# A change to a kernel

A Trainium2 kernel in raw Bass. Each change is traced through the code before it is run; then its result is given, and at the end why.

## The inputs

From the reference program:

~~~python
kernel_name = 'mk_early_fusion_d1_tok_img1024_r4_a6e3a4'
~~~

The reference program's inputs, by name, type and shape:

~~~text
x: float32 [32, 3, 96, 96]
txt: float32 [32, 77, 256]
L0_tok_W: float32 [256, 768]
L0_tok_b: float32 [256]
L0_tok_cls_token: float32 [1, 1, 256]
L0_tok_pos_enc: float32 [1, 37, 256]
L0_attn_Wq: float32 [256, 1024]
L0_attn_Wk: float32 [256, 1024]
L0_attn_Wv: float32 [256, 1024]
L0_attn_Wo: float32 [1024, 256]
L0_ffn_router_w: float32 [256, 8]
L0_ffn_router_b: float32 [8]
L0_ffn_w1: float32 [8, 256, 1024]
L0_ffn_b1: float32 [8, 1024]
L0_ffn_w2: float32 [8, 1024, 256]
L0_ffn_b2: float32 [8, 256]
~~~

## The kernel

This version passes the check below. Parts that the changes do not touch are left out, as marked.

~~~python
from contextlib import ExitStack
import concourse.bass as bass
from concourse import mybir
F32 = mybir.dt.float32
F32R = mybir.dt.float32r
BF16 = mybir.dt.bfloat16
I32 = mybir.dt.int32
ALU = mybir.AluOpType
ACT = mybir.ActivationFunctionType
AX = mybir.AxisListType
B, CH, IMG = 32, 3, 96
PX = 16
NPS = IMG // PX
NP = NPS * NPS
TXT = 77
T = 1 + NP + TXT
D = 256
H, DK = 16, 64
HD = H * DK
E, HID = 8, 1024
TOPK = 2
CAP = -(-B * T * 5 // (4 * E))
EPS = 1e-5
SCALE = DK ** -0.5
NEG = -3.0e38
OUT_OF_RANGE = 16384.0
GB = 4
G = B // GB
GT = GB * T
KC = D // 128
HP = H // 2
PAIRS = HP * GB // 2
PR = CH * PX
HPX = PX // 2
ROW = 272
GATE0, ID = D, D + E
CT = CAP // T
MC = HID // 128
SPLIT_N = (288, CAP - 288)
FIRST_TILES = SPLIT_N[0] // T
SLOT_PARTS = ((0, 3), (3, CT - 3))
XJOBS = [(k, part) for part in SLOT_PARTS for k in range(KC)]
EB = 8
AHEAD = 2
ROUTE_PARTS = (2, 5, 5, 6, 5, 5)
ROUTE_STEPS = sum(ROUTE_PARTS)
CONSTS, SMALL = 9, 64
PIX_ROWS = 16 * CH * GB // 2
TOKENS = 16 * 4
assert CAP == CT * T and GT <= 512 and IMG == NPS * PX
def build(nc, x, txt, tokW, tok_b, cls_token, pos_enc, Wq, Wk, Wv, Wo,
          router_w, router_b, w1, b1, w2, b2, out, slots):
    ctx = ExitStack()
    with ctx:
        def sem(name):
            return ctx.enter_context(nc.semaphore(name))
        base_addr = -(-nc.sbuf_base // 32) * 32
        used = [base_addr]
        def place(name, shape, dt=F32):
            size = 2 if dt == BF16 else 4
            for n in shape[1:]:
                size *= n
            t = nc.alloc_sbuf_tensor_at(name, shape, dt, offset=used[0])
            used[0] += -(-size // 32) * 32
            return t
# ... lines 66 to 72 left out
        mask = place("mask", [T, T])
# ... lines 74 to 89 left out
        xn = place("xn", [T, GB, D])
        hx = place("hx", [T, GB, D])
        h2 = place("h2", [T, GB, D])
        xT_hi = place("xT_hi", [128, KC, GT], F32R)
        xT_lo = place("xT_lo", [128, KC, GT], F32R)
        qT = place("qT", [128, 2, GT])
        kT = place("kT", [128, 2, GB, 2, T])
        vv = place("vv", [T, GB, HD])
        sm = place("sm", [T, 2, 4, T])
        pr = place("pr", [T, 4, 4, T])
        pT = place("pT", [T, 2, 4, T])
        oT_at = used[0]
        oT_hi = place("oT_hi", [128, HP, GT], F32R)
        oT_lo = place("oT_lo", [128, HP, GT], F32R)
        oT_end = used[0]
        x2T = nc.alloc_sbuf_tensor_at("x2T", [128, KC, GT], F32, offset=x2T_at)
        rows = place("rows", [T, GB, ROW])
        mx = place("mx", [T, 2, 4])
# ... lines 108 to 131 left out
        before = place("before", [T, GB + 1, E], BF16)
# ... lines 133 to 163 left out
        def psum(name):
            return ctx.enter_context(nc.psum_tensor(name, [128, 512], F32))
        bank = [psum(f"bank{i}") for i in range(3)]
        score_bank = [psum(f"score_bank{i}") for i in range(2)]
        pT_bank = psum("pT_bank")
        o_bank = [psum(f"o_bank{i}") for i in range(2)]
        ident_zero, ident_done = sem("ident_zero"), sem("ident_done")
        mask_zero, consts_done = sem("mask_zero"), sem("consts_done")
        fill_done, base_zero, key_pad = sem("fill_done"), sem("base_zero"), sem("key_pad")
        tokW_in, b1_in, small_in = sem("tokW_in"), sem("b1_in"), sem("small_in")
        stage_a_in, stage_b_in = sem("stage_a_in"), sem("stage_b_in")
        stage_a_hi, stage_b_hi = sem("stage_a_hi"), sem("stage_b_hi")
        stage_a_lo, stage_b_lo = sem("stage_a_lo"), sem("stage_b_lo")
        rows_in = [sem(f"rows_in{i}") for i in range(2)]
        pix_in, tokens_in = sem("pix_in"), sem("tokens_in")
        embedded, embT_done, packed = sem("embedded"), sem("embT_done"), sem("packed")
        slots_cleared, out_set = sem("slots_cleared"), sem("out_set")
        filled = sem("filled")
        act_drained, dve_drained = sem("act_drained"), sem("dve_drained")
        scores_done, max_done, bias_done = sem("scores_done"), sem("max_done"), sem("bias_done")
        exp_done, recip_done, normed = sem("exp_done"), sem("recip_done"), sem("normed")
        pT_done, pT_copied = sem("pT_done"), sem("pT_copied")
        o_done, o_hi, o_lo = sem("o_done"), sem("o_hi"), sem("o_lo")
        based, first_based, hx_done = sem("based"), sem("first_based"), sem("hx_done")
        stats1, moments1, vareps1, rstd1_done, xn_done = (sem(n) for n in ("stats1", "moments1", "vareps1", "rstd1_done", "xn_done"))
        stats2, moments2, vareps2, rstd2_done, xn2_done = (sem(n) for n in ("stats2", "moments2", "vareps2", "rstd2_done", "xn2_done"))
        routed, lexp_done = sem("routed"), sem("lexp_done")
        dispatched = sem("dispatched")
        waits_passed = sem("waits_passed")
        b2_in, meta_done = sem("b2_in"), sem("meta_done")
        slots_in = [sem(f"slots_in{i}") for i in range(2)]
        w1_hi_done, w1_lo_done, w2_hi_done, w2_lo_done = (sem(n) for n in ("w1_hi_done", "w1_lo_done", "w2_hi_done", "w2_lo_done"))
        w1_in, w2_in = sem("w1_in"), sem("w2_in")
        e_filled, gelu_done, hid_hi_done, hid_done = (sem(n) for n in ("e_filled", "gelu_done", "hid_hi_done", "hid_done"))
        xs_hi, xs_done, y_done, gated, added = (sem(n) for n in ("xs_hi", "xs_done", "y_done", "gated", "added"))
        block = ctx.enter_context(nc.Block())
        START = ([("W", "a")] * 4 + [("B", "d"), ("E", "d")] + [("X", "ad")] * 2
                 + [("V", "a"), ("V", "d")] * GB + [("Q", "d"), ("K", "ad"), ("Q", "d")])
        AT_E, AT_Y, AT_L, AT_X = 1, 8, 12, 13
        V_FIRST = {AT_X + 1: (0,), AT_X + 2: (1, 2), AT_X + 3: (3,)}
        V_SECOND = {PAIRS + 1: (0, 1), PAIRS + 2: (2, 3)}
        STATS2, MOMENTS2, NORM2 = {1: (0, 1), 2: (2, 3)}, 3, {5: (0, 1), 6: (2, 3)}
        STATS1, MOMENTS1, NORM1 = {7: (0, 1), 8: (2, 3)}, 8, {10: (0, 1), 11: (2, 3)}
        AT_PACK = 10
        AT_BASE, AT_RSTD1, AT_RSTD2 = 5, 9, 4
        WO_AT, WO_PARTS = 4, 4
        ROUTE_AT = {AT_L + 3: 1, PAIRS: 2, PAIRS + 1: 3, PAIRS + 2: 4}
        LAST_QK = PAIRS - 3
        def next_qk(n):
            return "KQ"[n % 2], n // 2 + 1 + n % 2
        def body_jobs(first, last):
            jobs = []
            for n in range(PAIRS + 3):
                if n < LAST_QK:
                    jobs.append(next_qk(n) + (("ad", "d")[n % 2],))
                if not last and n == AT_E:
                    jobs.append(("E", 0, "d"))
                if not first and n == AT_Y:
                    jobs += [("Y", 0, "a"), ("Y", 1, "d")]
                if not first and n == AT_L:
                    jobs.append(("L", 0, "d"))
                if not last and n == AT_X:
                    jobs += [("X", 0, "ad"), ("X", 1, "ad")]
                if not last:
                    jobs += [("V", 2 * b, "a") for b in V_FIRST.get(n, ())]
                    jobs += [("V", 2 * b + 1, "d") for b in V_SECOND.get(n, ())]
            if not first:
                jobs.append(("C", 0, "d"))
            jobs += [("O", 0, "d"), ("O", 1, "d")]
            if not last:
                jobs += [("Q", 0, "d"), ("K", 0, "ad"), ("Q", 1, "d")]
            return jobs
        START_JOBS = []
        seen = {}
        for name, by in START:
            START_JOBS.append((name, seen.get(name, 0), by))
            seen[name] = seen.get(name, 0) + 1
        END_JOBS = [("Y", 0, "a"), ("Y", 1, "d"), ("L", 0, "d"), ("C", 0, "d")]
        FIRST, STEADY, LAST = body_jobs(True, False), body_jobs(False, False), body_jobs(False, True)
        def count(jobs, engine=None):
            return sum(1 for j in jobs if engine is None or engine in j[2])
        def before_body(g, engine=None):
            n = count(START_JOBS, engine)
            if isinstance(g, int) and g == 0:
                return n
            n += count(FIRST, engine)
            k = count(STEADY, engine)
            return (g * k) + (n - k)
        def sequence(g):
            if isinstance(g, int) and g == 0:
                return START_JOBS + FIRST, len(START_JOBS)
            own = LAST if isinstance(g, int) and g == G - 1 else STEADY
            prev = START_JOBS + FIRST + STEADY
            return prev + own, len(prev)
        class Jobs:
            def __init__(self, where):
                if isinstance(where, str) and where == "start":
                    self.seq, self.at, self.g = START_JOBS, 0, None
                elif isinstance(where, str):
                    self.seq = START_JOBS + FIRST + STEADY * (G - 2) + LAST + END_JOBS
                    self.at, self.g = len(self.seq) - len(END_JOBS), None
                else:
                    self.seq, self.at = sequence(where)
                    self.g = where
            def index(self, name, k):
                for i in range(self.at, len(self.seq)):
                    if self.seq[i][:2] == (name, k):
                        return i
                raise KeyError((name, k))
            def bank(self, name, k):
                return bank[self.index(name, k) % len(bank)]
            def total(self, i, engine=None):
                own = count(self.seq[self.at:i + 1], engine) if i >= self.at else -count(self.seq[i + 1:self.at], engine)
                if self.g is None:
                    return count(self.seq[:i + 1], engine)
                return before_body(self.g, engine) + own
            def last_before(self, name, k):
                return max(i for i in range(self.at) if self.seq[i][:2] == (name, k))
            def filled(self, name, k):
                return self.total(self.index(name, k))
            def emptied(self, i):
                sems = {"a": act_drained, "d": dve_drained}
                return [(sems[e], self.total(i, e)) for e in self.seq[i][2]]
            def drained(self, name, k):
                return self.emptied(self.index(name, k))
            def bank_free(self, name, k):
                i = self.index(name, k) - len(bank)
                return self.emptied(i) if i >= 0 else []
        NF, NX = 2 * MC, len(XJOBS)
        ebanks = bank + score_bank + [pT_bank] + o_bank
        EXPERT_JOBS = [("S", 0, i) for i in range(NX)]
# ... lines 295 to 299 left out
        def ebank(name, e, k):
            return ebanks[EXPERT_JOBS.index((name, e, k)) % EB]
        def e_count(name, e, k):
            return EXPERT_JOBS.index((name, e, k)) + 1
        def ebank_free(name, e, k):
            i = EXPERT_JOBS.index((name, e, k)) - EB
            if i < 0:
                return []
            was, f, n = EXPERT_JOBS[i]
            return [{"H": (gelu_done, NF * f + n + 1), "S": (xs_done, NX * f + n + 1), "Y": (y_done, CT * f + n + 1)}[was]]
        def pair(g, n):
            return g * PAIRS + n
        def wait_all(eng, waits):
            for s, v in waits:
                eng.wait_ge(s, v)
        def halves(out_ap, a, b, start, stop, pe):
            pe.matmul(out_ap, a[0], b[0], start=start, stop=False)
            pe.matmul(out_ap, a[0], b[1], start=False, stop=False)
            return pe.matmul(out_ap, a[1], b[0], start=False, stop=stop)
        def wait_apart(eng, *waits):
            for s, v in waits:
                eng.wait_ge(s, v)
            if not all(isinstance(v, int) for _, v in waits):
                eng.sem_inc(waits_passed, 1)
        def attention_over(eng):
            eng.wait_ge(dispatched, 16 * TOPK * B)
            eng.wait_ge(out_set, 16 * G)
        @block.sync
        def _(sp):
            def load_pixels(g):
                for b in range(GB):
                    for c in range(CH):
                        src = x[bass.ds(GB * g + b, 1), c].rearrange("b (n r) w -> r (b n) w", r=PX)
                        sp.dma_start(pix[2 * PX * c:2 * PX * (c + 1):2, b, :, :], src).then_inc(rows_in[b // 2], 16)
                flat = pix[:, :, :, :].rearrange("p b n w -> p (b n w)")
                half = GB // 2 * NPS * IMG
                for i in range(2):
                    sp.wait_ge(rows_in[i], PIX_ROWS * (g + 1))
                    end = (i + 1) * half - HPX
                    start = 0 if i == 0 else half - HPX
                    sp.dma_start(flat[1:2 * PR:2, start:end], flat[0:2 * PR:2, start + HPX:end + HPX]).then_inc(pix_in, 16)
            def load_text(g):
                sp.dma_start(hraw[1 + NP:T, :, :], txt[bass.ts(g, GB)].rearrange("b t d -> t b d")).then_inc(tokens_in, 16)
                sp.dma_start(hraw[0:1, :, :], cls_token.broadcast_to([1, GB, D])).then_inc(tokens_in, 16)
            def place_patches():
                for q in range(2):
                    sp.dma_start(hraw[1:1 + NP, q:GB:2, :], emb[q * NP:(q + 1) * NP, :, :]).then_inc(tokens_in, 16)
            def set_out(g):
                sp.dma_start(out[bass.ts(g, GT), :].rearrange("(b t) d -> t b d", t=T), h2[:, :, :]).then_inc(out_set, 16)
            sp.dma_start(tok_raw[:, :, :], tokW.rearrange("(c p) f -> p c f", p=128)).then_inc(tokW_in, 16)
            load_pixels(0)
# ... lines 351 to 356 left out
            load_pixels(1)
            sp.wait_ge(fill_done, 2)
            for e in range(E):
                sp.dma_start(slots[e * CAP:(e + 1) * CAP, :].rearrange("(t p) r -> p t r", p=T), fill[:, :, :]).then_inc(slots_cleared, 16)
# ... lines 361 to 363 left out
            def body(g, first=False, last=False):
# ... lines 365 to 371 left out
                if not first:
                    wait_all(sp, jobs.emptied(jobs.last_before("O", 1)))
                    set_out(g - 1)
                if not last:
# ... lines 376 to 387 left out
            def load_w1(e):
                sp.dma_start(stage_a[:, :].rearrange("p (c n) -> p c n", c=KC), w1[bass.ds(e, 1)].rearrange("e (c p) n -> p (e c) n", p=128)).then_inc(w1_in, 16)
            def load_w2(e):
                sp.dma_start(stage_b[:, :].rearrange("p (c n) -> p c n", c=MC), w2[bass.ds(e, 1)].rearrange("e (c p) n -> p (e c) n", p=128)).then_inc(w2_in, 16)
            def load_slots(e):
                sp.dma_start(xs[e % 2][:, :, :], slots[e * CAP:(e + 1) * CAP, :].rearrange("(t p) r -> p t r", p=T)).then_inc(slots_in[e % 2], 16)
# ... lines 394 to 412 left out
        def _(pool):
            def after(*waits):
                wait_apart(pool, *waits)
            pool.memset(ident[:, :], 0.0).then_inc(ident_zero, 1)
            pool.wait_ge(ident_zero, 1)
            pool.affine_select(out=ident[:, :], in_=ident[:, :], compare_op=ALU.not_equal, fill=1.0, base=0,
                               pattern=[[-1, 128]], channel_multiplier=1).then_inc(ident_done, 1)
            pool.memset(fill[:, :, :], 0.0).then_inc(fill_done, 1)
            pool.memset(base[:, :], 0.0).then_inc(base_zero, 1)
            pool.memset(brow[:, :], 0.0).then_inc(base_zero, 1)
            pool.wait_ge(fill_done, 1)
            pool.iota(fill[:, :, ID:ID + 1], pattern=[[T, CT], [1, 1]], base=B * T, channel_multiplier=1,
                      allow_small_or_imprecise_dtypes=True).then_inc(fill_done, 1)
            pool.memset(mask[:, :], 0.0).then_inc(mask_zero, 1)
            pool.memset(upto[:, :], 1.0).then_inc(mask_zero, 1)
            pool.memset(ones[:, :], 1.0).then_inc(consts_done, 1)
# ... lines 429 to 436 left out
            pool.iota(io8[:, :, :], pattern=[[0, GB], [1, E]], base=-E, channel_multiplier=0,
                      allow_small_or_imprecise_dtypes=True).then_inc(consts_done, 1)
            pool.iota(tokid[:, :], pattern=[[T, GB]], base=0, channel_multiplier=1,
                      allow_small_or_imprecise_dtypes=True).then_inc(consts_done, 1)
            pool.wait_ge(small_in, SMALL)
            pool.tensor_tensor(base[0:1 + NP, :], base[0:1 + NP, :], brow[0:1 + NP, :], ALU.add).then_inc(consts_done, 1)
            def add_base(g, half):
                if half == 0:
                    after((tokens_in, TOKENS * (g + 1)), (consts_done, CONSTS))
                b = slice(2 * half, 2 * half + 2)
                pool.tensor_tensor(hraw[:, b, :], hraw[:, b, :], base[:, None, :].broadcast_to([T, 2, D]), ALU.add).then_inc(based, 1)
            def rstd(k, moments, vareps, done, mv, ve, out_t):
                after((moments, k + 1))
                pool.tensor_scalar(ve[:, :], mv[:, :, 1], EPS, 1.0, ALU.add, ALU.mult).then_inc(vareps, 1)
                after((vareps, k + 1))
                pool.tensor_tensor(out_t[:, :], ve[:, :], neg_half[:, :], ALU.pow).then_inc(done, 1)
            def dispatch(k, i):
                after((routed, ROUTE_STEPS * (k + 1)), (slots_cleared, 16 * (E + 1)))
                b, j = divmod(i, TOPK)
                pool.indirect_dma_start(slots, bass.IndirectOffsetOnAxis(ap=slot[:, j, b:b + 1], axis=0),
                                        rows[:, b, :], None, bounds_check=E * CAP - 1, oob_is_err=False).then_inc(dispatched, 16)
# ... lines 458 to 491 left out
            def add_results(e):
                for t in range(CT):
                    pool.wait_ge(gated, CT * e + t + 1)
                    pool.indirect_dma_start(out, bass.IndirectOffsetOnAxis(ap=dest[e % 2][:, t:t + 1], axis=0),
                                            yout[:, t, :], None, compute_op=ALU.add).then_inc(added, 16)
# ... lines 497 to 501 left out
        def _(act):
            act.dma_start(b1_raw[:, :], b1.rearrange("e (m p) -> (e m) p", p=128)).then_inc(b1_in, 16)
            def drain(jobs, name, k, dst, src, **kw):
                act.wait_ge(filled, jobs.filled(name, k))
                act.activation(dst, src, ACT.Copy, **kw).then_inc(act_drained, 1)
            def drain_x(jobs, k):
                drain(jobs, "X", k, xT_hi[:, k, :], jobs.bank("X", k)[:, 0:GT])
            def drain_k(jobs, c):
                drain(jobs, "K", c, kT[0:DK, c % 2, :, 0, :], jobs.bank("K", c)[0:DK, 0:GT].rearrange("p (b t) -> p b t", b=GB))
            def drain_v(jobs, b):
                drain(jobs, "V", 2 * b, vv[:, b, 0:512], jobs.bank("V", 2 * b)[0:T, :])
            def drain_y(jobs):
                drain(jobs, "Y", 0, x2T[:, 0, :], jobs.bank("Y", 0)[:, 0:GT])
            def pack(g):
                act.wait_ge(pix_in, 32 * (g + 1))
                if not (isinstance(g, int) and g == 0):
                    act.wait_ge(embedded, g)
                act.activation(tok[:, :, :], pix[:, :, :, :].rearrange("p b n w -> p (b n w)").rearrange("p (t j) -> p j t", j=PX)[:, 0:HPX, :],
                               ACT.Copy).then_inc(packed, 1)
# ... lines 521 to 525 left out
            act.dma_start(router_bb[:, :, :], router_b.rearrange("(o b e) -> o b e", o=1, b=1).broadcast_to([T, GB, E])).then_inc(small_in, 16)
            act.wait_ge(base_zero, 2)
            act.dma_start(base[0:1 + NP, :], pos_enc[0, :, :]).then_inc(small_in, 16)
            act.dma_start(brow[1:1 + NP, :], tok_b.rearrange("(o d) -> o d", o=1).broadcast_to([NP, D])).then_inc(small_in, 16)
# ... lines 530 to 537 left out
            act.activation(wqkv_hi[:, :, HD:2 * HD], stage_a[:, :].rearrange("p (c n) -> p c n", c=KC), ACT.Copy).then_inc(stage_a_hi, 1)
            for k in range(KC):
                drain_x(jobs, k)
            pack(1)
            for b in range(GB):
                drain_v(jobs, b)
            act.wait_ge(key_pad, 1)
            drain_k(jobs, 0)
            def router_exp(k):
                act.wait_ge(routed, ROUTE_STEPS * k + ROUTE_PARTS[0])
                act.activation(ex[:, :, :], ls[:, :, :], ACT.Exp).then_inc(lexp_done, 1)
            def body(g, first=False, last=False):
                jobs = Jobs(g)
                for n in range(PAIRS + 3):
                    if 1 <= n <= LAST_QK and n % 2 == 1:
                        drain_k(jobs, n // 2 + 1)
                    if not first and n == AT_Y + 1:
                        drain_y(jobs)
# ... lines 556 to 561 left out
                    if 3 <= n:
                        m = n - 3
                        c, b = m // 2, 2 * (m % 2)
                        if first and m == 0:
                            act.wait_ge(slots_cleared, 16 * (E + 1))
                        act.wait_ge(o_done, pair(g, m + 1))
                        act.activation(oT_hi[:, c, b * T:(b + 2) * T], o_bank[m % 2][:, 0:2 * T], ACT.Copy).then_inc(o_hi, 1)
                    if 2 <= n < PAIRS + 2:
                        m = n - 2
                        act.wait_ge(pT_done, pair(g, m + 1))
                        act.activation(pT[:, m % 2, :, :], pT_bank[0:T, 0:4 * T].rearrange("p (i q) -> p i q", i=4), ACT.Copy).then_inc(pT_copied, 1)
                    if n < PAIRS:
                        act.wait_ge(bias_done, pair(g, n + 1))
                        if not (first and n < 4):
                            act.wait_ge(pT_done, pair(g, n - 3))
                        for i in range(4):
                            a = act.activation(pr[:, n % 4, i, :], sm[:, n % 2, i, :], ACT.Exp, bias=nb[:, n % 2, i:i + 1],
# ... lines 579 to 598 left out
            def split_w1(e, k):
                if k == 0:
                    act.wait_ge(w1_in, 16 * (e + 1))
                c = slice(k % 2 * 512, k % 2 * 512 + 512)
                act.activation(w1_hi[:, k // 2, c], stage_a[:, :].rearrange("p (c n) -> p c n", c=KC)[:, k // 2, c], ACT.Copy).then_inc(w1_hi_done, 1)
            def split_w2(e, k):
                if k == 0:
                    act.wait_ge(w2_in, 16 * (e + 1))
                c = slice(2 * k, 2 * k + 2)
                act.activation(w2_hi[e % 2][:, c, :], stage_b[:, :].rearrange("p (c n) -> p c n", c=MC)[:, c, :], ACT.Copy).then_inc(w2_hi_done, 1)
            def drain_slots(e):
                for i, (k, (t0, nt)) in enumerate(XJOBS):
                    act.wait_ge(e_filled, e_count("S", e, i))
                    act.activation(xsT_hi[:, k, t0 * T:(t0 + nt) * T], ebank("S", e, i)[:, 0:nt * T], ACT.Copy).then_inc(xs_hi, 1)
            def first_layer(e):
                for j in range(NF):
                    i, m = divmod(j, MC)
                    if e == 0 and j in (1, 3, 5, 7):
                        split_w2(0, j // 2)
                    act.wait_ge(e_filled, e_count("H", e, j))
                    if NF * e + j >= 4:
                        act.wait_ge(hid_done, NF * e + j - 3)
                    act.activation(gl[:, j % 4, 0:SPLIT_N[i]], ebank("H", e, j)[:, 0:SPLIT_N[i]], ACT.Gelu,
                                   bias=b1T[:, MC * e + m:MC * e + m + 1]).then_inc(gelu_done, 1)
            def gate_results(e, t):
                act.wait_ge(y_done, CT * e + t + 1)
                if t == 0 and e > 0:
                    act.wait_ge(added, 16 * CT * e)
                act.activation(yout[:, t, :], ysum[:, t, :], ACT.Copy, scale=gate[e % 2][:, t:t + 1]).then_inc(gated, 1)
# ... lines 628 to 647 left out
        def _(dve):
            def split_low(lo, whole, hi, done):
                dve.tensor_tensor(lo, whole, hi.bitcast(F32), ALU.subtract).then_inc(done, 1)
            def drain(jobs, name, k, dst, src):
                dve.wait_ge(filled, jobs.filled(name, k))
                dve.tensor_copy(dst, src).then_inc(dve_drained, 1)
            def drain_x(jobs, k):
                dve.wait_ge(filled, jobs.filled("X", k))
                dve.wait_ge(act_drained, jobs.total(jobs.index("X", k), "a"))
                split_low(xT_lo[:, k, :], jobs.bank("X", k)[:, 0:GT], xT_hi[:, k, :], dve_drained)
            def drain_q(jobs, c):
                drain(jobs, "Q", c, qT[:, c % 2, :], jobs.bank("Q", c)[:, 0:GT])
            def drain_k(jobs, c):
                drain(jobs, "K", c, kT[DK:128, c % 2, :, 1, :], jobs.bank("K", c)[DK:128, 0:GT].rearrange("p (b t) -> p b t", b=GB))
            def drain_v(jobs, b):
                drain(jobs, "V", 2 * b + 1, vv[:, b, 512:1024], jobs.bank("V", 2 * b + 1)[0:T, :])
            def drain_o(jobs, g, k):
                dve.wait_ge(filled, jobs.filled("O", k))
                if not (isinstance(g, int) and g == 0):
                    dve.wait_ge(out_set, 16 * g)
                dve.tensor_tensor(h2[:, 2 * k:2 * k + 2, :], jobs.bank("O", k)[0:T, :].rearrange("p (b d) -> p b d", b=2),
                                  hx[:, 2 * k:2 * k + 2, :], ALU.add).then_inc(dve_drained, 1)
            def statistics(b, src, st, stats):
                dve.bn_stats(st[:, b, :], src[:, b, :]).then_inc(stats, 1)
            def moments(k, st, mv, stats, done):
                wait_apart(dve, (stats, GB * k + GB))
                for b in range(GB):
                    i = dve.bn_aggr(mv[:, b, :], st[:, b, :])
                i.then_inc(done, 1)
            def normalise(b, dst, src, mv, rstd, done):
                dve.tensor_scalar(dst, src, mv[:, b, 0:1], rstd[:, b:b + 1], ALU.subtract, ALU.mult).then_inc(done, 1)
            def drain_embedded(g):
                dve.wait_ge(embedded, g + 1)
                dve.tensor_copy(embT[:, :, :], score_bank[0][:, 0:KC * GB * NP].rearrange("p (k t) -> p k t", k=KC)).then_inc(embT_done, 1)
            def drain_e(jobs):
                drain(jobs, "E", 0, emb[:, :, :], jobs.bank("E", 0)[0:2 * NP, :].rearrange("p (k d) -> p k d", k=2))
            dve.memset(kT[:, :, :, :, :], 0.0).then_inc(key_pad, 1)
            jobs = Jobs("start")
            drain(jobs, "B", 0, b1T[:, :], jobs.bank("B", 0)[:, 0:E * MC])
            dve.wait_ge(stage_a_hi, 1)
            split_low(wqkv_lo[:, :, 2 * HD:], stage_a[:, :].rearrange("p (c n) -> p c n", c=KC), wqkv_hi[:, :, 2 * HD:], stage_a_lo)
            drain_embedded(0)
            drain_e(jobs)
# ... lines 691 to 707 left out
            dve.wait_ge(stage_a_hi, 2)
            split_low(wqkv_lo[:, :, HD:2 * HD], stage_a[:, :].rearrange("p (c n) -> p c n", c=KC), wqkv_hi[:, :, HD:2 * HD], stage_a_lo)
            for b in range(GB):
                drain_v(jobs, b)
            drain_embedded(1)
            drain_q(jobs, 0)
            dve.wait_ge(key_pad, 1)
            drain_k(jobs, 0)
            drain_q(jobs, 1)
            dve.wait_ge(consts_done, CONSTS)
            def over_experts(ap):
                return ap[:, :, None].broadcast_to([T, GB, E])
            def route(jobs, k, part):
                at = [ROUTE_STEPS * k + sum(ROUTE_PARTS[:part])]
                made = [0]
                def step(ins):
                    ins.then_inc(routed, 1)
                    made[0] += 1
                def latest():
                    dve.wait_ge(routed, at[0] + made[0])
# ... lines 728 to 783 left out
            def normalise_rows(k, b):
                dve.wait_ge(rstd2_done, k + 1)
                normalise(b, rows[:, b, 0:D], h2[:, b, :], mv2, rstd2, xn2_done)
            def body(g, first=False, last=False):
                jobs = Jobs(g)
                for n in range(PAIRS + 3):
                    if 1 <= n <= LAST_QK:
                        name, c = next_qk(n - 1)
                        (drain_k if name == "K" else drain_q)(jobs, c)
                    if not last and n == AT_E + 1:
                        drain_e(jobs)
                    if not first and n == AT_Y + 1:
                        drain(jobs, "Y", 1, x2T[:, 1, :], jobs.bank("Y", 1)[:, 0:GT])
                    if not first and n == AT_L + 1:
                        route(jobs, g - 1, 0)
                    if not last and n == AT_X:
                        for k in range(KC):
                            drain_x(jobs, k)
                    if n < PAIRS:
                        wait_apart(dve, (scores_done, pair(g, n + 1)))
                        for i in range(4):
                            m = dve.tensor_tensor_reduce(sm[:, n % 2, i, :], score_bank[n % 2][0:T, i * T:(i + 1) * T], mask[:, :],
                                                         1.0, NEG, ALU.add, ALU.max, mx[:, n % 2, i:i + 1])
                        m.then_inc(max_done, 1)
                        dve.wait_ge(max_done, pair(g, n + 1))
                        dve.tensor_scalar(nb[:, n % 2, :], mx[:, n % 2, :], -SCALE, None, ALU.mult).then_inc(bias_done, 1)
                    if 1 <= n <= PAIRS:
                        dve.wait_ge(exp_done, pair(g, n))
                        dve.reciprocal(rc[:, (n - 1) % 4, :], rs[:, (n - 1) % 4, :]).then_inc(recip_done, 1)
                    if 3 <= n:
                        m = n - 3
                        c, b = m // 2, 2 * (m % 2)
                        dve.wait_ge(o_hi, pair(g, m + 1))
                        split_low(oT_lo[:, c, b * T:(b + 2) * T], o_bank[m % 2][:, 0:2 * T], oT_hi[:, c, b * T:(b + 2) * T], o_lo)
                    if first and n - 1 - WO_AT in range(WO_PARTS):
# ... lines 819 to 830 left out
                    if not last:
# ... lines 832 to 842 left out
                        for b in V_SECOND.get(n, ()):
                            drain_v(jobs, b)
                if not last and not (isinstance(g, int) and g == G - 2):
                    drain_embedded(g + 2)
                if not first:
                    route(jobs, g - 1, 5)
                for k in range(2):
                    drain_o(jobs, g, k)
                    if last:
                        dve.wait_ge(dve_drained, jobs.total(jobs.index("O", k), "d"))
                        for b in (2 * k, 2 * k + 1):
                            statistics(b, h2, st2, stats2)
                if not last:
                    drain_q(jobs, 0)
                    drain_k(jobs, 0)
                    drain_q(jobs, 1)
                if not first:
                    wait_apart(dve, (dispatched, 16 * TOPK * GB * g))
            body(0, first=True)
            for g in range(1, G - 2):
                body(g)
            body(G - 2)
            body(G - 1, last=True)
            jobs = Jobs("end")
            moments(G - 1, st2, mv2, stats2, moments2)
# ... lines 868 to 872 left out
            def w1_low(e):
                for k in range(4):
                    c = slice(k % 2 * 512, k % 2 * 512 + 512)
                    dve.wait_ge(w1_hi_done, 4 * e + k + 1)
                    split_low(w1_lo[:, k // 2, c], stage_a[:, :].rearrange("p (c n) -> p c n", c=KC)[:, k // 2, c], w1_hi[:, k // 2, c], w1_lo_done)
            def w2_low(e, k):
                c = slice(2 * k, 2 * k + 2)
                dve.wait_ge(w2_hi_done, 4 * e + k + 1)
                split_low(w2_lo[e % 2][:, c, :], stage_b[:, :].rearrange("p (c n) -> p c n", c=MC)[:, c, :], w2_hi[e % 2][:, c, :], w2_lo_done)
            def drain_slots(e):
                for i, (k, (t0, nt)) in enumerate(XJOBS):
                    dve.wait_ge(xs_hi, NX * e + i + 1)
                    split_low(xsT_lo[:, k, t0 * T:(t0 + nt) * T], ebank("S", e, i)[:, 0:nt * T],
                              xsT_hi[:, k, t0 * T:(t0 + nt) * T], xs_done)
# ... lines 887 to 902 left out
            def second_layer(e, t):
                dve.wait_ge(e_filled, e_count("Y", e, t))
                if e == 0 and t == 0:
                    dve.wait_ge(b2_in, 16)
                if e > 0:
                    dve.wait_ge(gated, CT * (e - 1) + t + 1)
                dve.tensor_tensor(ysum[:, t, :], ebank("Y", e, t)[0:T, 0:D], b2b[:, e, :], ALU.add).then_inc(y_done, 1)
# ... lines 910 to 925 left out
        def _(pe):
            def claim(jobs, name, k):
                wait_all(pe, jobs.bank_free(name, k))
                return jobs.bank(name, k)
            def embed(g):
                pe.wait_ge(packed, g + 1)
                if not (isinstance(g, int) and g < 2):
                    pe.wait_ge(max_done, pair(g - 1, 0))
                elif g == 1:
                    pe.wait_ge(embT_done, 1)
                for k in range(KC):
                    for j in range(HPX):
                        m = pe.matmul(score_bank[0][:, k * GB * NP:(k + 1) * GB * NP], embW[:, j, k * 128:(k + 1) * 128], tok[:, j, :],
                                      start=(j == 0), stop=(j == HPX - 1))
                m.then_inc(embedded, 1)
            def transpose_patches(jobs, g):
                pe.wait_ge(embT_done, g + 1)
                dst = claim(jobs, "E", 0)
                for i in range(2):
                    for k in range(KC):
                        o = i * D + k * 128
                        m = pe.transpose(dst[0:2 * NP, o:o + 128], embT[:, k, i * 2 * NP:(i + 1) * 2 * NP], ident[:, :])
                m.then_inc(filled, 1)
            def transpose_tokens(jobs, name, src, k):
                dst = claim(jobs, name, k)
                for b in range(GB):
                    m = pe.transpose(dst[:, b * T:(b + 1) * T], src[:, b, k * 128:(k + 1) * 128], ident[0:T, 0:T])
                m.then_inc(filled, 1)
            def project(jobs, name, c):
                dst = claim(jobs, name, c)[:, 0:GT]
                col = (0 if name == "Q" else HD) + c * 128
                for k in range(KC):
                    m = halves(dst, (wqkv_hi[:, k, col:col + 128], wqkv_lo[:, k, col:col + 128]),
                               (xT_hi[:, k, :], xT_lo[:, k, :]), k == 0, k == KC - 1, pe)
                m.then_inc(filled, 1)
            def project_v(jobs, i):
                b, half = divmod(i, 2)
                if i == 0:
                    wait_all(pe, jobs.drained("X", KC - 1))
                    dst = jobs.bank("V", i)[0:T, :]
                else:
                    dst = claim(jobs, "V", i)[0:T, :]
                col = 2 * HD + half * 512
                for k in range(KC):
                    m = halves(dst, (xT_hi[:, k, b * T:(b + 1) * T], xT_lo[:, k, b * T:(b + 1) * T]),
                               (wqkv_hi[:, k, col:col + 512], wqkv_lo[:, k, col:col + 512]), k == 0, k == KC - 1, pe)
                m.then_inc(filled, 1)
            def project_o(jobs, i):
                dst = claim(jobs, "O", i)
                for b in (2 * i, 2 * i + 1):
                    for c in range(HP):
                        m = halves(dst[0:T, (b % 2) * D:(b % 2 + 1) * D],
                                   (oT_hi[:, c, b * T:(b + 1) * T], oT_lo[:, c, b * T:(b + 1) * T]),
                                   (wo_hi[:, c, :], wo_lo[:, c, :]), c == 0, c == HP - 1, pe)
                m.then_inc(filled, 1)
# ... lines 981 to 1005 left out
            project(jobs, "Q", 0)
            pe.wait_ge(stage_a_lo, 2)
            project(jobs, "K", 0)
            project(jobs, "Q", 1)
            pe.wait_ge(consts_done, CONSTS)
            pe.wait_ge(small_in, SMALL)
            pe.wait_ge(key_pad, 1)
            def scores(g, n, jobs, first):
                c, b0 = n // 2, 2 * (n % 2)
                if b0 == 0:
                    wait_all(pe, jobs.emptied(jobs.last_before("K", 0) if c == 0 else jobs.index("K", c)))
                if n == 0 and not (isinstance(g, int) and g == G - 1):
                    pe.wait_ge(embT_done, g + 2)
                elif not (first and n < 2):
                    pe.wait_ge(max_done, pair(g, n - 1))
                for b in range(2):
                    m = pe.matmul(score_bank[n % 2][0:T, b * 2 * T:(b + 1) * 2 * T], qT[:, c % 2, (b0 + b) * T:(b0 + b + 1) * T],
                                  kT[:, c % 2, b0 + b, :, :], start=True, stop=True)
                m.then_inc(scores_done, 1)
            def transpose_probs(g, n, first):
                pe.wait_ge(normed, pair(g, n + 1))
                if not (first and n < 1):
                    pe.wait_ge(pT_copied, pair(g, n))
                for i in range(4):
                    m = pe.transpose(pT_bank[0:T, i * T:(i + 1) * T], pr[:, n % 4, i, :], ident[0:T, 0:T])
                m.then_inc(pT_done, 1)
            def weigh_values(g, n, first):
                c, b0 = n // 2, 2 * (n % 2)
                pe.wait_ge(pT_copied, pair(g, n + 1))
                if not (first and n < 2):
                    pe.wait_ge(o_lo, pair(g, n - 1))
                for b in range(2):
                    for h in range(2):
                        v0 = (2 * c + h) * DK
                        m = pe.matmul(o_bank[n % 2][h * DK:(h + 1) * DK, b * T:(b + 1) * T], vv[:, b0 + b, v0:v0 + DK], pT[:, n % 2, 2 * b + h, :],
                                      start=True, stop=True)
                m.then_inc(o_done, 1)
            def logits(jobs):
                if jobs.index("Y", 1) + len(bank) > jobs.index("L", 0):
                    wait_all(pe, jobs.drained("Y", 0) + jobs.drained("Y", 1))
                    dst = jobs.bank("L", 0)
                else:
                    dst = claim(jobs, "L", 0)
                for b in range(GB):
                    for c in range(KC):
                        m = pe.matmul(dst[0:T, b * E:(b + 1) * E], x2T[:, c, b * T:(b + 1) * T], router_sb[:, c, :], start=(c == 0), stop=(c == KC - 1))
                m.then_inc(filled, 1)
            def count_places(jobs, k):
                pe.wait_ge(routed, ROUTE_STEPS * k + sum(ROUTE_PARTS[:5]))
                dst = claim(jobs, "C", 0)[0:T, 0:GB * E]
                pe.matmul(dst, upto[:, :], chosen[:, :, :], start=True, stop=False)
                pe.matmul(dst, ones[:, :], before[:, 0:GB, :], start=False, stop=True).then_inc(filled, 1)
            def body(g, first=False, last=False):
                jobs = Jobs(g)
                for k in (2 * GB - 2, 2 * GB - 1):
                    wait_all(pe, jobs.emptied(jobs.last_before("V", k)))
                for n in range(PAIRS + 3):
                    if not last and n == AT_X:
# ... lines 1064 to 1093 left out
                if first:
                    pe.wait_ge(stage_b_lo, 1 + WO_PARTS)
                pe.wait_ge(o_lo, pair(g, PAIRS))
                for k in range(2):
                    project_o(jobs, k)
# ... lines 1099 to 1113 left out
            def e_claim(name, e, k):
                wait_all(pe, ebank_free(name, e, k))
                return ebank(name, e, k)
            def transpose_slots(e):
                pe.wait_ge(slots_in[e % 2], 16 * (e // 2 + 1))
                for i, (k, (t0, nt)) in enumerate(XJOBS):
                    dst = e_claim("S", e, i)
                    for t in range(nt):
                        m = pe.transpose(dst[:, t * T:(t + 1) * T], xs[e % 2][:, t0 + t, k * 128:(k + 1) * 128], ident[0:T, 0:T])
                    m.then_inc(e_filled, 1)
            def first_layer(e):
                pe.wait_ge(w1_lo_done, 4 * (e + 1))
                for j in range(NF):
                    if j in (0, MC):
                        pe.wait_ge(xs_done, NX * e + (KC if j == 0 else NX))
                    i, m_ = divmod(j, MC)
                    dst = e_claim("H", e, j)
                    s, w = SPLIT_N[0] * i, SPLIT_N[i]
                    for k in range(KC):
                        m = halves(dst[:, 0:w], (w1_hi[:, k, m_ * 128:(m_ + 1) * 128], w1_lo[:, k, m_ * 128:(m_ + 1) * 128]),
                                   (xsT_hi[:, k, s:s + w], xsT_lo[:, k, s:s + w]), k == 0, k == KC - 1, pe)
                    m.then_inc(e_filled, 1)
            def second_layer(e, t):
                if t in (0, FIRST_TILES):
                    pe.wait_ge(hid_done, NF * e + (MC if t == 0 else NF))
                dst = e_claim("Y", e, t)
                for m_ in range(MC):
                    m = halves(dst[0:T, 0:D], (hid_hi[:, m_, t * T:(t + 1) * T], hid_lo[:, m_, t * T:(t + 1) * T]),
                               (w2_hi[e % 2][:, m_, :], w2_lo[e % 2][:, m_, :]), m_ == 0, m_ == MC - 1, pe)
                m.then_inc(e_filled, 1)
# ... lines 1144 to 1151 left out
_INS = ["x", "txt", "L0_tok_W", "L0_tok_b", "L0_tok_cls_token", "L0_tok_pos_enc", "L0_attn_Wq", "L0_attn_Wk",
        "L0_attn_Wv", "L0_attn_Wo", "L0_ffn_router_w", "L0_ffn_router_b", "L0_ffn_w1", "L0_ffn_b1", "L0_ffn_w2",
        "L0_ffn_b2"]
def kernel(**inputs):
# ... lines 1156 to 1160 left out
    for name in _INS:
        a = np.ascontiguousarray(inputs[name])
        arrays[f"in_{name}_dram"] = a
        args.append(nc.dram_tensor(f"in_{name}_dram", a.shape, mybir.dt.from_np(a.dtype), kind="ExternalInput").ap())
    out = nc.dram_tensor("out_dram", (B * T + CAP, D), F32, kind="ExternalOutput").ap()
    slots = nc.dram_tensor("slots_dram", (E * CAP, ROW), F32).ap()
# ... lines 1167 to 1170 left out
~~~

## The check

Each version is built for the chip and then run in the instruction-level simulator with its race detector on. The run must end, and the outputs must be finite and agree with the reference within bounds. A version can fail by a data race, a semaphore race, a deadlock, NaN or inf, wrong values, a read of memory that it has not written, or a refusal by the build. The simulator fills memory that was never written with NaN and refuses most reads of bytes that still belong to an earlier tile.

## Change 1, to the kernel above

~~~diff
--- before.py
+++ after.py
@@ -93,7 +93,7 @@
         xT_hi = place("xT_hi", [128, KC, GT], F32R)
         xT_lo = place("xT_lo", [128, KC, GT], F32R)
         qT = place("qT", [128, 2, GT])
-        kT = place("kT", [128, 2, GB, 2, T])
+        kT = place("kT", [128, 2, GT])
         vv = place("vv", [T, GB, HD])
         sm = place("sm", [T, 2, 4, T])
         pr = place("pr", [T, 4, 4, T])
@@ -169,7 +169,7 @@
         o_bank = [psum(f"o_bank{i}") for i in range(2)]
         ident_zero, ident_done = sem("ident_zero"), sem("ident_done")
         mask_zero, consts_done = sem("mask_zero"), sem("consts_done")
-        fill_done, base_zero, key_pad = sem("fill_done"), sem("base_zero"), sem("key_pad")
+        fill_done, base_zero = sem("fill_done"), sem("base_zero")
         tokW_in, b1_in, small_in = sem("tokW_in"), sem("b1_in"), sem("small_in")
         stage_a_in, stage_b_in = sem("stage_a_in"), sem("stage_b_in")
         stage_a_hi, stage_b_hi = sem("stage_a_hi"), sem("stage_b_hi")
@@ -198,7 +198,7 @@
         xs_hi, xs_done, y_done, gated, added = (sem(n) for n in ("xs_hi", "xs_done", "y_done", "gated", "added"))
         block = ctx.enter_context(nc.Block())
         START = ([("W", "a")] * 4 + [("B", "d"), ("E", "d")] + [("X", "ad")] * 2
-                 + [("V", "a"), ("V", "d")] * GB + [("Q", "d"), ("K", "ad"), ("Q", "d")])
+                 + [("V", "a"), ("V", "d")] * GB + [("Q", "d"), ("K", "a"), ("Q", "d")])
         AT_E, AT_Y, AT_L, AT_X = 1, 8, 12, 13
         V_FIRST = {AT_X + 1: (0,), AT_X + 2: (1, 2), AT_X + 3: (3,)}
         V_SECOND = {PAIRS + 1: (0, 1), PAIRS + 2: (2, 3)}
@@ -215,7 +215,7 @@
             jobs = []
             for n in range(PAIRS + 3):
                 if n < LAST_QK:
-                    jobs.append(next_qk(n) + (("ad", "d")[n % 2],))
+                    jobs.append(next_qk(n) + (("a", "d")[n % 2],))
                 if not last and n == AT_E:
                     jobs.append(("E", 0, "d"))
                 if not first and n == AT_Y:
@@ -231,7 +231,7 @@
                 jobs.append(("C", 0, "d"))
             jobs += [("O", 0, "d"), ("O", 1, "d")]
             if not last:
-                jobs += [("Q", 0, "d"), ("K", 0, "ad"), ("Q", 1, "d")]
+                jobs += [("Q", 0, "d"), ("K", 0, "a"), ("Q", 1, "d")]
             return jobs
         START_JOBS = []
         seen = {}
@@ -507,7 +507,7 @@
             def drain_x(jobs, k):
                 drain(jobs, "X", k, xT_hi[:, k, :], jobs.bank("X", k)[:, 0:GT])
             def drain_k(jobs, c):
-                drain(jobs, "K", c, kT[0:DK, c % 2, :, 0, :], jobs.bank("K", c)[0:DK, 0:GT].rearrange("p (b t) -> p b t", b=GB))
+                drain(jobs, "K", c, kT[:, c % 2, :], jobs.bank("K", c)[:, 0:GT])
             def drain_v(jobs, b):
                 drain(jobs, "V", 2 * b, vv[:, b, 0:512], jobs.bank("V", 2 * b)[0:T, :])
             def drain_y(jobs):
@@ -541,7 +541,6 @@
             pack(1)
             for b in range(GB):
                 drain_v(jobs, b)
-            act.wait_ge(key_pad, 1)
             drain_k(jobs, 0)
             def router_exp(k):
                 act.wait_ge(routed, ROUTE_STEPS * k + ROUTE_PARTS[0])
@@ -657,8 +656,6 @@
                 split_low(xT_lo[:, k, :], jobs.bank("X", k)[:, 0:GT], xT_hi[:, k, :], dve_drained)
             def drain_q(jobs, c):
                 drain(jobs, "Q", c, qT[:, c % 2, :], jobs.bank("Q", c)[:, 0:GT])
-            def drain_k(jobs, c):
-                drain(jobs, "K", c, kT[DK:128, c % 2, :, 1, :], jobs.bank("K", c)[DK:128, 0:GT].rearrange("p (b t) -> p b t", b=GB))
             def drain_v(jobs, b):
                 drain(jobs, "V", 2 * b + 1, vv[:, b, 512:1024], jobs.bank("V", 2 * b + 1)[0:T, :])
             def drain_o(jobs, g, k):
@@ -681,7 +678,6 @@
                 dve.tensor_copy(embT[:, :, :], score_bank[0][:, 0:KC * GB * NP].rearrange("p (k t) -> p k t", k=KC)).then_inc(embT_done, 1)
             def drain_e(jobs):
                 drain(jobs, "E", 0, emb[:, :, :], jobs.bank("E", 0)[0:2 * NP, :].rearrange("p (k d) -> p k d", k=2))
-            dve.memset(kT[:, :, :, :, :], 0.0).then_inc(key_pad, 1)
             jobs = Jobs("start")
             drain(jobs, "B", 0, b1T[:, :], jobs.bank("B", 0)[:, 0:E * MC])
             dve.wait_ge(stage_a_hi, 1)
@@ -711,8 +707,6 @@
                 drain_v(jobs, b)
             drain_embedded(1)
             drain_q(jobs, 0)
-            dve.wait_ge(key_pad, 1)
-            drain_k(jobs, 0)
             drain_q(jobs, 1)
             dve.wait_ge(consts_done, CONSTS)
             def over_experts(ap):
@@ -789,7 +783,8 @@
                 for n in range(PAIRS + 3):
                     if 1 <= n <= LAST_QK:
                         name, c = next_qk(n - 1)
-                        (drain_k if name == "K" else drain_q)(jobs, c)
+                        if name == "Q":
+                            drain_q(jobs, c)
                     if not last and n == AT_E + 1:
                         drain_e(jobs)
                     if not first and n == AT_Y + 1:
@@ -802,7 +797,7 @@
                     if n < PAIRS:
                         wait_apart(dve, (scores_done, pair(g, n + 1)))
                         for i in range(4):
-                            m = dve.tensor_tensor_reduce(sm[:, n % 2, i, :], score_bank[n % 2][0:T, i * T:(i + 1) * T], mask[:, :],
+                            m = dve.tensor_tensor_reduce(sm[:, n % 2, i, :], score_bank[i % 2][0:T, (2 * (n % 2) + i // 2) * T:(2 * (n % 2) + i // 2 + 1) * T], mask[:, :],
                                                          1.0, NEG, ALU.add, ALU.max, mx[:, n % 2, i:i + 1])
                         m.then_inc(max_done, 1)
                         dve.wait_ge(max_done, pair(g, n + 1))
@@ -854,7 +849,6 @@
                             statistics(b, h2, st2, stats2)
                 if not last:
                     drain_q(jobs, 0)
-                    drain_k(jobs, 0)
                     drain_q(jobs, 1)
                 if not first:
                     wait_apart(dve, (dispatched, 16 * TOPK * GB * g))
@@ -1009,18 +1003,20 @@
             project(jobs, "Q", 1)
             pe.wait_ge(consts_done, CONSTS)
             pe.wait_ge(small_in, SMALL)
-            pe.wait_ge(key_pad, 1)
             def scores(g, n, jobs, first):
                 c, b0 = n // 2, 2 * (n % 2)
                 if b0 == 0:
                     wait_all(pe, jobs.emptied(jobs.last_before("K", 0) if c == 0 else jobs.index("K", c)))
+                    wait_all(pe, jobs.emptied(jobs.last_before("Q", c) if c < 2 else jobs.index("Q", c)))
                 if n == 0 and not (isinstance(g, int) and g == G - 1):
                     pe.wait_ge(embT_done, g + 2)
                 elif not (first and n < 2):
                     pe.wait_ge(max_done, pair(g, n - 1))
                 for b in range(2):
-                    m = pe.matmul(score_bank[n % 2][0:T, b * 2 * T:(b + 1) * 2 * T], qT[:, c % 2, (b0 + b) * T:(b0 + b + 1) * T],
-                                  kT[:, c % 2, b0 + b, :, :], start=True, stop=True)
+                    for h in range(2):
+                        o, head = (2 * (n % 2) + b) * T, slice(h * DK, (h + 1) * DK)
+                        tokens = slice((b0 + b) * T, (b0 + b + 1) * T)
+                        m = pe.matmul(score_bank[h][0:T, o:o + T], qT[head, c % 2, tokens], kT[head, c % 2, tokens], start=True, stop=True)
                 m.then_inc(scores_done, 1)
             def transpose_probs(g, n, first):
                 pe.wait_ge(normed, pair(g, n + 1))
~~~

### Trace

1. Hunks in order.
- `kT` shrinks from `[128, 2, GB, 2, T]` to `[128, 2, GT]`.
- Semaphore `key_pad` removed.
- `START`, and both places in `body_jobs`: K jobs go from "ad" to "a"; counts of `dve_drained` change.
- ACT `drain_k` copies all 128 partitions, columns 0:GT, of the K bank; its `key_pad` wait removed.
- DVE `drain_k`, the `kT` memset and the `key_pad` wait removed; of the Q and K jobs DVE drains only the Q jobs.
- `tensor_tensor_reduce` reads `score_bank[i % 2]` at column block `2 * (n % 2) + i // 2`.
- DVE tail `drain_k(jobs, 0)` removed; PE `key_pad` wait removed.
- `scores` gains a wait on the Q drain and issues four 64-partition matmuls into `score_bank[h]` at `o = (2 * (n % 2) + b) * T`.

2. Numbers. NPS = 6, NP = 36, T = 1 + 36 + 77 = 114, GT = 456, HP = 8, PAIRS = 16, LAST_QK = 13, G = 8. Four blocks of 114 fp32 are 456 columns, inside the 512 of a bank. SBUF shrinks, so no space sum is needed. The outputs sit on partitions 0:114, so all four quadrants are written.

3. Operands. `qT[head, c % 2, tokens]` is [64, 114] as stationary and `kT[head, c % 2, tokens]` is [64, 114] as moving. Both start at partition 0 for h = 0 and partition 64 for h = 1, so the two heads are different row tiles. Do two row tiles write one bank? `score_bank[h]` gives h = 0 bank 0 and h = 1 bank 1, which keeps them apart. `embed` writes `score_bank[0]` with another tile shape, but `scores` at n = 0 waits `embT_done`, which follows `embedded`.

4. Is every byte of `kT` written before it is read, now that the memset is gone? ACT writes `kT[:, c % 2, :]` whole from `jobs.bank("K", c)[:, 0:GT]`, which `project` fills on 128 partitions. `scores` waits `jobs.emptied(...)` of that K job when `b0 == 0`; for a job marked "a" that is `act_drained`. The start drains K0 into slot 0. Body n = 0 gives `next_qk(0)` = ("K", 1), drained at n = 1 into slot 1 and read at n = 2. No unwritten read remains.

5. Index mapping. PE puts batch b, head h of pair n into bank h, block 2(n%2) + b. DVE index i reads bank i % 2 = h, block 2(n%2) + i // 2 = b, so i = 2b + h. `weigh_values` reads `pT[:, n % 2, 2 * b + h, :]`, which matches. For n = 1, i = 3: bank 1, columns 342:456, which is b = 1, h = 1. The values would be right.

6. Drain counts. Each K job now counts once on `act_drained`, and ACT's `drain` increments it once. DVE lost one increment per K job (start, six in the body at n − 1 = 0, 2, …, 12 giving K1..K7 is seven, and the tail), and each of those jobs lost its "d". The list gives K at n = 0, 2, …, 12, which is c = 1..7, seven jobs; ACT drains at n = 1, 3, …, 13 with c = n // 2 + 1 = 1..7, also seven. The figure six above was wrong; seven is the count on both sides, and the totals agree.

7. Q wait. In the old code the DVE K drain followed the Q drain in DVE's stream, which covered `qT`. The new wait replaces that. `last_before("Q", 0)` and `last_before("Q", 1)` find the start or tail jobs; `next_qk` at n = 1, 3, …, 11 gives Q2..Q7, found by `index`. Can it deadlock? Q2 is listed at n = 1, DVE drains it at the head of n = 2, and `scores` needs it at n = 4. DVE's drain comes two trips before the need, so no cycle shows in the printed lines. The PE `body` calls are left out.

8. Overwrite of `kT`. ACT `drain_k(jobs, 2)` at n = 3 writes slot 0, last read by scores n = 0 and 1. It waits `filled` of K2, a job listed at n = 2. Whether that projection follows `scores` n = 1 rests on the omitted PE body; the slot and its timing are the same as for the old ACT half, now widened to 128 partitions, and matmuls complete in program order by the Trainium skill's "TensorE: Matmul & The Clock Gate".

9. Banks shared between PE and DVE. Before the change pair n owned `score_bank[n % 2]`, and the wait `pe.wait_ge(max_done, pair(g, n - 1))` meant that pairs 0..n−2 had been reduced, which freed that bank. The wait is unchanged, but every pair now uses both banks.
- g = 0, n = 0: PE waits `embT_done >= 2`, writes both banks at columns 0:228, and increments `scores_done` to 1. DVE waits `scores_done >= 1` and reads both banks at 0:228.
- g = 0, n = 1: `b0 = 2`, so no K or Q wait; `first and n < 2` skips the `max_done` wait. PE writes both banks at columns 228:456. Nothing in `scores` orders this against DVE's four reads of pair 0.
- n = 5: PE waits `max_done >= 4`, so pairs 0..3 are reduced. It writes 228:456 while DVE may be reading pair 4 at 0:228.
- n = 15 of g = 7: the wait is `max_done >= 126`, pairs up to 13 of that group; pair 14 is still open.
Are the bytes disjoint? Yes: the same columns were last read by pair n − 2, which the wait covers. Does that suffice? The Trainium skill's "PSUM — Partial Sum Buffer" states that a TensorE write and a VectorE read on the same bank and quadrant collide even at different columns, and that guarding must be by bank. Both sides cover partitions 0:114 of both banks.

10. Could another wait close it? The other PE waits printed for the loop are `normed >= pair(g, n + 1)` in `transpose_probs` and `pT_copied` in `weigh_values`. ACT copies `pT` for m = n − 2 and drains `o_bank` for m = n − 3, so these stages trail the scores. On the first trips they have no earlier pair to wait on. Job claims wait on drains of `bank`, and DVE's drains at the head of trip n precede its reduce of trip n. The call order in the PE `body` is left out, so an unseen wait cannot be excluded; no printed line makes scores n wait for `max_done >= pair(g, n)`.

11. Written-bits. Each score matmul has `start=True, stop=True`; clearing a bank's bits leaves the other blocks' data in place and nothing accumulates, so no wrong sum arises there. `embed` waits `max_done >= pair(g - 1, 0)`, all earlier pairs reduced, before it writes bank 0.

12. Weighing. Shapes, tile positions, mapping, coverage of `kT` and drain counts all close. The one open item is step 9: PE's writes for pair n and DVE's reads for pair n − 1 share both score banks with no ordering, first at g = 0, n = 1, and again on nearly every pair. The lack of ordering does not depend on the schedule. The forecast is a PSUM bank conflict reported as a data race; a pass would need the detector to judge only overlapping bytes or an omitted line to supply the wait.

Verdict before the run: it fails with a data race (chance of passing: 22 in 100).

### Result

The version failed with a data race.

~~~text
PsumBankConflict: PSUM bank conflict (core 0): DVE READ(score_bank0) and the earlier PE WRITE(score_bank0) both use PSUM bank 3, partitions 0-31, and nothing orders them: the earlier instruction is PE instruction #140 and engine DVE is only synchronized with PE instructions through #131.
Prior Instruction I-7438 :  PE Matmult out=[dt.float32@score_bank0_set+342:[[512, 114], [1, 114]]] in=[dt.float32@kT_77_set+342:[[912, 64], [1, 114]], dt.float32@qT_76_set+342:[[912, 64], [1, 114]]] start_tensor_calc=True stop_tensor_calc=True tile_size=(64, 128) tile_position=(0, 0) 
Current Instruction I-3946 : DVE TENSOR_TENSOR_REDUCE_ADD_MAX wait:S[scores_done]>=1 out=[dt.float32@sm_79_set:[[912, 114], [1, 114]], dt.float32@mx_86_set:[[8, 114], [1, 1]]] in=[dt.float32@score_bank0_set:[[512, 114], [1, 114]], dt.float32@mask_54_set:[[114, 114], [1, 114]], -300000000000000000000000000000000000000, 1] isa_opcode=174 verify=True op_name=TENSOR_TENSOR_REDUCE_ADD_MAX rd1_en=True subdim=0 shape=CustomDveShape.TTSS imm2=0.0 row=1 perf_max=0 stateful=False 
~~~

## Trying a fix

Step 9 found it: PE #140 writes `score_bank0` at +342 (pair 1, b = 1, h = 0) while DVE's pair 0 read at column 0 knows PE only through #131. While every pair uses both banks, the repair must make each pair's writes follow the previous pair's reduction; merging heads into one bank, with nothing to order them, would collide row tiles.

~~~diff
--- before.py
+++ after.py
@@ -1011,6 +1011,6 @@
                 if n == 0 and not (isinstance(g, int) and g == G - 1):
                     pe.wait_ge(embT_done, g + 2)
-                elif not (first and n < 2):
-                    pe.wait_ge(max_done, pair(g, n - 1))
+                else:
+                    pe.wait_ge(max_done, pair(g, n))
                 for b in range(2):
                     for h in range(2):
~~~

With `max_done >= pair(g, n)` all earlier reads of both banks are over before pair n is written, pair 1 of group 0 included. At n = 0 `embT_done` already follows the previous group's reductions, and the last group takes the new wait. The wait value is reached by DVE's reduction of pair n - 1, which needs only jobs listed up to trip n - 1 in the printed lines. A cycle through the left-out PE body is the main risk, and a hidden second fault the other. Chance of passing: 85 in 100.

The patched version passed the check.

The run confirms that PE's writes of a pair now follow DVE's reduction of the pair before, and that no cycle arises in the left-out PE `body`, the risk that the forecast left open. The patch cures the fault with one wait, needed since every pair uses both banks. It gives up the overlap of scores n with reduction n − 1 and keeps the rest of the change. The patched version was not run on a chip.

## Why change 1 failed

The Trainium skill's "PSUM — Partial Sum Buffer" sets the rule: guard PSUM by bank and quadrant, not by address. Before the change pair n had `score_bank[n % 2]` to itself, so the wait for pair n − 2, skipped for the first two pairs, was enough. On a chip (not run), overlapping accesses raise `PSUM_COLLISION` and return wrong reads, by that page.

The trace in hindsight. Step 9 decided it. Step 6's "six in the body" was false; K1..K7 is seven, as the step itself corrected. Step 7's "two trips before the need" and step 9's g = 7 value 126 recount correctly. The result settles step 10's doubt that an omitted PE `body` line supplies the wait, and step 12's doubt that only overlapping bytes count. Steps 7, 8 and 10 rested on the left-out PE `body`; the patched version's pass shows no deadlock and no early overwrite of `kT` there. Step 3's "`scores` at n = 0 waits `embT_done`" does not hold at g = G − 1, where the failing version waits on `max_done` instead. Step 10's list of PE waits is incomplete: `transpose_probs` also waits `pT_copied` and `weigh_values` also waits `o_lo`. The `o_lo` wait is skipped for the first two pairs, so it does not order the reported accesses.

To carry over. When a change moves matmul outputs from one PSUM bank per trip to column blocks of shared banks, recheck the producer's wait by bank and quadrant: it must cover the reader of the previous trip, including first trips where the wait is skipped.
